# Layer-1 tile pipeline: neighbour and self products moved to separate PSUM banks, ScalarE drains the neighbour part, and the moment step is split

A Trainium2 kernel in raw Bass, reviewed for correctness before it was run.

## The reference

~~~python
import numpy as np
import jax
import jax.numpy as jnp
def _softmax(x, axis=-1):
    return jax.nn.softmax(x, axis=axis)
def _gelu(x):
    return jax.nn.gelu(x, approximate=True)
def _silu(x):
    return jax.nn.silu(x)
def _sigmoid(x):
    return jax.nn.sigmoid(x)
def _layernorm(x, axis=-1, eps=1e-05):
    m = jnp.mean(x, axis=axis, keepdims=True)
    v = jnp.var(x, axis=axis, keepdims=True)
    return (x - m) / jnp.sqrt(v + eps)
def _scatter_add(tgt, idx, src, axis=0):
    return tgt.at[idx].add(src)
def _segment_sum(src, seg, n):
    return jax.ops.segment_sum(src, seg, n)
kernel_name = 'mk_adj_resnorm_d2_adj_r2_5184ae'
def setup_inputs(seed: int=0):
    np.random.seed(seed)
    _w = jnp.asarray
    def _rec_inputs():
        import jax
        import jax.numpy as jnp
        _gk = jax.random.key(seed)
        x = -0.0002928 + 1 * jax.random.normal(jax.random.fold_in(_gk, 1), (4096, 256), jnp.float32)
        _a = jax.random.bernoulli(jax.random.fold_in(_gk, 2), 0.000976562, (4096, 4096))
        adj = _a.astype(jnp.int32)
        return (x, adj)
    x, adj = _rec_inputs()
    def _L0_gnn_setup():
        import jax, jax.numpy as jnp
        import numpy as np
        N = 4096
        D_IN = 256
        D_OUT = 256
        key = jax.random.key(seed)
        k1, k2, k3, k4 = jax.random.split(key, 4)
        node_feats = jax.random.normal(k1, (N, D_IN), dtype=jnp.float32)
        adj_matrix = jax.random.randint(k2, (N, N), 0, 2, dtype=jnp.int32)
        w_self = jax.random.normal(k3, (D_OUT, D_IN), dtype=jnp.float32) * D_IN ** (-0.5)
        w_neigh = jax.random.normal(k4, (D_OUT, D_IN), dtype=jnp.float32) * D_IN ** (-0.5)
        return {'node_feats': node_feats, 'adj_matrix': adj_matrix, 'w_self': w_self, 'w_neigh': w_neigh}
    _L0_gnn_all = _L0_gnn_setup()
    _L0_gnn_in = {k: v for k, v in _L0_gnn_all.items() if k in ('w_self', 'w_neigh')}
    del _L0_gnn_all
    def _L1_gnn_setup():
        import jax, jax.numpy as jnp
        import numpy as np
        N, D_IN, D_OUT = (4096, 256, 256)
        key = jax.random.key(seed)
        ks = jax.random.split(key, 8)
        scale_in = 1.0 / np.sqrt(D_IN)
        scale_cat = 1.0 / np.sqrt(2 * D_OUT)
        return {'x': jax.random.normal(ks[0], (N, D_IN), dtype=jnp.float32), 'adj': jax.random.randint(ks[1], (N, N), 0, 2, dtype=jnp.int32), 'W_self': jax.random.uniform(ks[2], (D_IN, D_OUT), jnp.float32, -scale_in, scale_in), 'b_self': jax.random.uniform(ks[3], (D_OUT,), jnp.float32, -scale_in, scale_in), 'W_nb': jax.random.uniform(ks[4], (D_IN, D_OUT), jnp.float32, -scale_in, scale_in), 'b_nb': jax.random.uniform(ks[5], (D_OUT,), jnp.float32, -scale_in, scale_in), 'W_comb': jax.random.uniform(ks[6], (2 * D_OUT, D_OUT), jnp.float32, -scale_cat, scale_cat), 'b_comb': jax.random.uniform(ks[7], (D_OUT,), jnp.float32, -scale_cat, scale_cat)}
    _L1_gnn_all = _L1_gnn_setup()
    _L1_gnn_in = {k: v for k, v in _L1_gnn_all.items() if k in ('W_self', 'b_self', 'W_nb', 'b_nb', 'W_comb', 'b_comb')}
    del _L1_gnn_all
    return {'x': x, 'adj': adj, 'L0_gnn_w_self': _L0_gnn_in['w_self'], 'L0_gnn_w_neigh': _L0_gnn_in['w_neigh'], 'L1_gnn_W_self': _L1_gnn_in['W_self'], 'L1_gnn_b_self': _L1_gnn_in['b_self'], 'L1_gnn_W_nb': _L1_gnn_in['W_nb'], 'L1_gnn_b_nb': _L1_gnn_in['b_nb'], 'L1_gnn_W_comb': _L1_gnn_in['W_comb'], 'L1_gnn_b_comb': _L1_gnn_in['b_comb']}
def reference(x, adj, L0_gnn_w_self, L0_gnn_w_neigh, L1_gnn_W_self, L1_gnn_b_self, L1_gnn_W_nb, L1_gnn_b_nb, L1_gnn_W_comb, L1_gnn_b_comb):
    import jax
    import jax.numpy as jnp
    def _L0_gnn_ref(node_feats, adj_matrix, w_self, w_neigh):
        import jax, jax.numpy as jnp
        import numpy as np
        N = 4096
        D_IN = 256
        D_OUT = 256
        adj_f = adj_matrix.astype(node_feats.dtype)
        s = adj_f @ node_feats[:, 0]
        has_neigh = jnp.sum(adj_matrix, axis=1) > 0
        s = jnp.where(has_neigh, s, jnp.zeros_like(s))
        neigh_term = s[:, None] * jnp.sum(w_neigh, axis=1)[None, :]
        return jax.nn.relu(node_feats @ w_self.T + neigh_term)
    def _L1_gnn_ref(x, adj, W_self, b_self, W_nb, b_nb, W_comb, b_comb):
        import jax, jax.numpy as jnp
        import numpy as np
        N, D_IN, D_OUT = (4096, 256, 256)
        mask = (adj > 0).astype(x.dtype)
        deg = jnp.sum(mask, axis=1, keepdims=True)
        agg = mask @ x / jnp.maximum(deg, 1.0)
        self_f = x @ W_self + b_self
        nb_f = agg @ W_nb + b_nb
        combined = jnp.concatenate([self_f, nb_f], axis=-1)
        out = combined @ W_comb + b_comb
        return jax.nn.relu(out)
    x = _layernorm(x + _L0_gnn_ref(x, adj, L0_gnn_w_self, L0_gnn_w_neigh), axis=-1)
    x = _layernorm(x + _L1_gnn_ref(x, adj, L1_gnn_W_self, L1_gnn_b_self, L1_gnn_W_nb, L1_gnn_b_nb, L1_gnn_W_comb, L1_gnn_b_comb), axis=-1)
    return x
_drawn_inputs = setup_inputs
def setup_inputs(seed=0):
    import zlib
    import numpy as np
    out = dict(_drawn_inputs(seed))
    spreads = {}
    factors = {'L1_gnn_b_self': 6.279, 'L1_gnn_b_nb': 5.302, 'L1_gnn_b_comb': 3.203}
    for name, (base, spread) in spreads.items():
        noise = np.random.default_rng([zlib.crc32(name.encode()), seed]).standard_normal(out[name].shape)
        drawn = base * np.exp(spread * noise) if base else spread * noise
        out[name] = jnp.asarray(drawn.astype(out[name].dtype))
    for name, factor in factors.items():
        out[name] = (out[name] * factor).astype(out[name].dtype)
    return out
~~~

## The kernel before

This version passed the check below.

Parts that the change does not touch are left out, as marked.

~~~python
from contextlib import ExitStack
import concourse.bass as bass
from concourse import mybir
from concourse.alu_op_type import AluOpType as ALU
ACT = mybir.ActivationFunctionType
F32 = mybir.dt.float32
F16 = mybir.dt.float16
BF16 = mybir.dt.bfloat16
FP8 = mybir.dt.float8e4
AX = mybir.AxisListType
I32 = mybir.dt.int32
U8 = mybir.dt.uint8
P = 128
N = 4096
D = 256
DH = D // P
IW = 512
GROUPS = N // IW
TPG = IW // P
JT = N // P
CT = 2
CHUNKS = JT // CT
SLOTS = 4
EARLY = 3
BEHIND_CHUNK = {0: ["turn 2"], 1: ["turn 3"], 2: ["product 2"], 4: ["product 3"], 6: ["turn 4"],
                7: ["turn 5"], 8: ["product 4"], 10: ["product 5"]}
FOLD_GROUP = 1
AHEAD = 6
RSQRT_SEED = float(0x5F1FFFF9)
RSQRT_GAIN, RSQRT_TERM = 0.703952253, 2.38924456
SCALE = 2.0 ** 11
EPS = 1e-5
ONE_FP8 = 56.0
SREP = 32
BN = 6
RAW_AHEAD = 4
MANTISSA = 23
LAST_GATHER = 2
INV_STEPS = 11
def build(nc, adjT, xtile, xT, xcol, w0T, wnT, wsT, wbT, wc, bcol, bcomb, ident_d, comb_d, sel_d, out):
    with ExitStack() as ctx:
        def sb(name, shape, dt):
            return ctx.enter_context(nc.sbuf_tensor(name, shape, dt))
        def sem(name):
            return ctx.enter_context(nc.semaphore(name))
# ... lines 46 to 58 left out
        x1hl = sb("x1hl", [P, JT * 2 * D], F16)
        ARENA = 7168
        arena = sb("arena", [P, ARENA], F32)
        SLOTW = CT * IW
        stage = [arena[:, k * SLOTW:(k + 1) * SLOTW].bitcast(I32) for k in range(SLOTS)]
        GD = TPG * D
        x0 = arena[:, SLOTS * SLOTW:SLOTS * SLOTW + GD]
        x0T = arena[:, SLOTS * SLOTW + GD:SLOTS * SLOTW + 2 * GD]
        x1s = arena[:, SLOTS * SLOTW + 2 * GD:SLOTS * SLOTW + 3 * GD]
        x1f = [arena[:, k * GD:(k + 1) * GD] for k in range(2)]
        z = [arena[:, 2 * GD + k * GD:3 * GD + k * GD] for k in range(2)]
        x1T = [arena[:, (4 + k) * GD:(5 + k) * GD].bitcast(F16) for k in range(2)]
        selfb = [arena[:, 6 * GD + k * D:6 * GD + (k + 1) * D] for k in range(2)]
        x_early = [part32[:, (GROUPS - 2) * ROW32 + e * GD:(GROUPS - 2) * ROW32 + (e + 1) * GD]
                   for e in range(EARLY)]
        l0_32 = x1hl[:, :].bitcast(F32)
        w0 = sb("w0", [P, DH * D], F32)
        wself_hi, wself_lo = (sb("wself_" + part, [P, DH * D], F16) for part in ("hi", "lo"))
        wnb_hi, wnb_lo, wnb_hi2 = (sb("wnb_" + part, [P, DH * D], F16) for part in ("hi", "lo", "hi2"))
        wmax = sb("wmax", [P, 2], F32)
        wexp = sb("wexp", [P, 2], I32)
        wscale = sb("wscale", [P, 2], F32)
        wunscale = sb("wunscale", [P, 2], F32)
        wnsum = sb("wnsum", [P, D], F32)
        bias3 = sb("bias3", [3, D], BF16)
        ones3 = sb("ones3", [3, P], BF16)
        ident = sb("ident", [P, P], F32)
        ident16 = sb("ident16", [P, P], F16)
# ... lines 87 to 93 left out
        rdeg = sb("rdeg", [P, JT], F32)
        nb_scale = sb("nb_scale", [P, JT], F32)
        stats = sb("stats", [P, TPG * BN], F32)
        mv = sb("mv", [P, TPG * 2], F32)
        ve = sb("ve", [P, TPG], F32)
        sd = sb("sd", [P, TPG], F32)
        r0 = sb("r0", [P, TPG], F32)
        r1 = sb("r1", [P, TPG], F32)
        rt = sb("rt", [P, TPG], F32)
        mv2 = [sb("mv2_%d" % b, [P, TPG * 2], F32) for b in range(2)]
        rstd2 = [sb("rstd2_%d" % b, [P, TPG], F32) for b in range(2)]
        shift = [sb("shift%d" % b, [P, TPG], F32) for b in range(2)]
# ... lines 106 to 120 left out
        def ps(name, banks):
            return ctx.enter_context(nc.psum_tensor(name, [P, banks * 512], F32))
        acc0 = ps("acc0", 2)
        acc1 = ps("acc1", 2)
        work = ps("work", 2)
        psS = ps("psS", 1)
        psX = ps("psX", 1)
        fin = acc1
        names = """w0_in comb_in bias_steps bsum_ready xc_in wn_in ident_in const_in b_in raw_in adj0 adj1 adj2 adj3 x0_in x0T_in ones_set xs_ready
            wprod_ready wprod_taken bias_ready mask_ready l0_ready s_ready srow_ready comb_ready
            comb_taken scol_ready guard_in rdeg_ready pre_ready u_ready st_ready mv_ready ve_ready sd_ready
            r_steps rstd_ready x1s_ready hi_ready lo_ready sum_ready part_ready acc0_ready
            x1f_ready xt_ready x1T_ready agg_ready sum2_ready fin_ready selfb_ready v_ready z_ready st2_ready
            mv2_ready ve2_ready sd2_ready r2_steps rstd2_ready out_ready acc1_ready whole1_ready out_done0 out_done1 prep dmax_ready wmax_ready wsum_ready wscale_steps wscale_ready wparts_ready wmax_sum ident16_ready agg_hi agg_lo nb_scale_ready turned xT_taken l0_taken shift_ready pool_steps last_shift act_out""".split()
        S = {n: sem(n) for n in names}
        adj_in = [S["adj%d" % k] for k in range(SLOTS)]
        x_early_in = [sem("x_early_in%d" % e) for e in range(EARLY)]
        out_done = [S["out_done%d" % k] for k in range(2)]
        block = ctx.enter_context(nc.Block())
        @block.sync
        def _(sp):
            def load(chunk, slot):
                sp.dma_start(stage[slot], adjT[bass.ds(chunk, 1), :, :].rearrange("c p n -> p (c n)")
                             ).then_inc(adj_in[slot], 16)
            for s in range(SLOTS):
                load(s, s)
            with sp.Fori(1, GROUPS * CHUNKS // SLOTS) as m:
                for s in range(SLOTS):
                    sp.wait_ge(S["mask_ready"], m * SLOTS + (s + 1 - SLOTS))
                    load(m * SLOTS + s, s)
            for n, g in enumerate(FINAL_ORDER):
                for h in range(2):
                    if n < GROUPS - 1 or h == 1:
# ... lines 154 to 161 left out
        def _(pool):
# ... lines 163 to 196 left out
            for m in range(1, 3):
# ... lines 198 to 200 left out
                step(nc.gpsimd.tensor_tensor(bacc, bacc, bsum, ALU.add))
            nc.gpsimd.tensor_copy(bias3[:, :], bacc).then_inc(S["bias_ready"], 1)
            for g in range(EARLY, GROUPS):
                if g + 2 < GROUPS:
                    next_xT(g + 2)
                next_x(g)
            def x1_float32(n):
                if n == 0:
                    pool.wait_ge(S["lo_ready"], JT)
                if n >= 2:
                    pool.wait_ge(S["z_ready"], TPG * (n - 1))
                for k in range(TPG):
                    o = (FINAL_ORDER[n] * TPG + k) * 2 * D
                    nc.gpsimd.tensor_tensor(x1f[n % 2][:, k * D:(k + 1) * D], x1hl[:, o:o + D],
                                            x1hl[:, o + D:o + 2 * D], ALU.add).then_inc(S["x1f_ready"], 1)
            taken = [0]
            def link(ins):
# ... lines 218 to 220 left out
            def scale_and_shift(n):
                moments = mv2[n % 2][:, :].rearrange("p (k c) -> p c k", c=2)
                scale = rstd2[n % 2]
                tt, ts = nc.gpsimd.tensor_tensor, nc.gpsimd.tensor_scalar
                pool.wait_ge(S["mv2_ready"], TPG * (n + 1))
                if n >= 2:
                    pool.wait_ge(S["act_out"], TPG * (n - 1))
                link(ts(pve[:, :], moments[:, 1, :], EPS * SCALE * SCALE, None, ALU.add))
                link(ts(pr[:, :].bitcast(I32), pve[:, :].bitcast(I32), -0.5, RSQRT_SEED, ALU.mult, ALU.add))
                link(tt(pu[:, :], pr[:, :], pr[:, :], ALU.mult))
# ... lines 231 to 237 left out
                link(ts(pve[:, :], pve[:, :], 15 / 8, None, ALU.add))
                link(tt(scale[:, :], pr2[:, :], pve[:, :], ALU.mult))
                link(tt(pu[:, :], moments[:, 0, :], scale[:, :], ALU.mult))
                ts(shift[n % 2][:, :], pu[:, :], -1.0, None, ALU.mult).then_inc(S["shift_ready"], 1)
            x1_float32(0)
            x1_float32(1)
# ... lines 244 to 248 left out
        def _(act):
            for g in range(GROUPS):
                if g == GROUPS - 2:
                    act.wait_ge(S["u_ready"], TPG * EARLY)
                if g == GROUPS - 1:
                    act.wait_ge(S["bias_ready"], 1)
                for c in range(CHUNKS):
                    act.wait_ge(adj_in[c % SLOTS], 16 * (g * CHUNKS // SLOTS + c // SLOTS + 1))
                    o = (g * JT + c * CT) * IW
                    nc.scalar.activation(mask8[:, o:o + CT * IW], stage[c % SLOTS], ACT.Sign, saturate=False
                                         ).then_inc(S["mask_ready"], 1)
            def transposed(n):
                for h in range(2):
                    act.wait_ge(S["xt_ready"], 2 * n + h + 1)
                    if n >= 2 and h == 0:
                        act.wait_ge(S["fin_ready"], TPG * (n - 1))
                    if n == 0 and h == 0:
                        act.wait_ge(S["lo_ready"], JT)
                    bank = (psS if h == 0 else psX)[:, :].bitcast(F16)
                    nc.scalar.copy(x1T[n % 2][:, h * 1024:(h + 1) * 1024], bank).then_inc(S["x1T_ready"], 1)
            def sum_high(n, half=None):
                g = FINAL_ORDER[n]
                if n == 2:
                    act.wait_ge(S["whole1_ready"], 1)
                else:
                    act.wait_ge(S["agg_ready"], n + 1 if n < 2 else n + (half or 0))
                nc.scalar.activation(columns_of(sum_parts(g, 0), half), columns_of(sums(g), half), ACT.Copy, scale=2.0 ** -11).then_inc(S["agg_hi"], 1)
            def act_norm(n, tiles):
                if n < GROUPS - 1:
                    act.wait_ge(S["shift_ready"], n + 1)
                else:
                    act.wait_ge(S["last_shift"], 1)
                for k in tiles:
                    nc.scalar.activation(z[n % 2][:, k * D:(k + 1) * D], z[n % 2][:, k * D:(k + 1) * D],
                                         ACT.Identity, bias=shift[n % 2][:, k:k + 1], scale=rstd2[n % 2][:, k:k + 1]
                                         ).then_inc(S["act_out"], 1)
            def self_parts(n, tiles):
                for k in tiles:
                    t = n * TPG + k
                    act.wait_ge(S["fin_ready"], t + 1)
                    if t >= 2:
                        act.wait_ge(S["v_ready"], t - 1)
                    nc.scalar.activation(selfb[t % 2], fin[:, (t % 2) * 512 + D:(t % 2) * 512 + 2 * D],
                                         ACT.Copy, scale=wunscale[:, 0:1]).then_inc(S["selfb_ready"], 1)
            sum_high(0)
            act.wait_ge(S["acc1_ready"], 1)
            nc.scalar.activation(sums(1), acc1[:, :], ACT.Copy, scale=0.5).then_inc(S["whole1_ready"], 1)
            for n in range(GROUPS - 1):
                if n == 0:
                    transposed(0)
                    sum_high(1)
                    sum_high(2)
                if n < GROUPS - 2:
                    self_parts(n, (0, 1))
                    if n >= 1:
                        act_norm(n - 1, range(TPG))
                    transposed(n + 1)
                    self_parts(n, (2, 3))
                    for m in range(3, GROUPS - 1):
                        if SUM_STEPS[m][-1] == n:
                            sum_high(m)
                else:
                    act_norm(n - 1, range(TPG))
                    self_parts(n, (0,))
                    for half in range(2):
                        sum_high(n + 1, half)
                    self_parts(n, (1, 2))
                    transposed(n + 1)
                    self_parts(n, (3,))
            self_parts(GROUPS - 1, range(TPG))
            act_norm(GROUPS - 2, range(TPG))
            act_norm(GROUPS - 1, (2, 3))
        @block.vector
        def _(dve):
            nc.vector.memset(xs[:, :], 0.0).then_inc(S["prep"], 1)
            nc.vector.memset(ones3[:, :], 1.0).then_inc(S["ones_set"], 1)
            nc.vector.memset(ones_r, 1.0).then_inc(S["ones_set"], 1)
            xsv = xs[:, :].rearrange("p (j c) -> p c j", c=SREP)
            dve.wait_ge(S["xc_in"], 16)
            dve.wait_ge(S["prep"], 1)
            nc.vector.tensor_copy(xsv[:, 0, :], xc[:, :]).then_inc(S["prep"], 1)
            dve.wait_ge(S["prep"], 2)
# ... lines 331 to 348 left out
            def take_l0(g, half, bank):
                dve.wait_ge(S["l0_ready"], 2 * g + (half + 1))
                nc.vector.tensor_copy(l0_32[:, bass.ds(g * GD + half * 2 * D, 2 * D)], bank).then_inc(S["l0_taken"], 1)
            take_xT(0)
            take_xT(1)
# ... lines 354 to 372 left out
            def pre_act(g, k):
# ... lines 374 to 376 left out
                nc.vector.scalar_tensor_tensor(out=x1s[:, k * D:(k + 1) * D], in0=wnsum[:, :],
                                               scalar=scol[:, k:k + 1],
                                               in1=l0_32[:, bass.ds(g * GD + k * D, D)],
                                               op0=ALU.mult, op1=ALU.add).then_inc(S["pre_ready"], 1)
            def residual(g, x, k):
                if k == 0 and x is x0:
                    dve.wait_ge(S["x0_in"], g * 16 + (16 - 16 * EARLY))
                dve.wait_ge(S["pre_ready"], g * TPG + k + 1)
                nc.vector.scalar_tensor_tensor(out=x0[:, k * D:(k + 1) * D], in0=x1s[:, k * D:(k + 1) * D],
                                               scalar=0.0, in1=x[:, k * D:(k + 1) * D],
                                               op0=ALU.max, op1=ALU.add).then_inc(S["u_ready"], 1)
            def halves(src, k, value, count, done):
                dve.wait_ge(value, count)
                nc.vector.bn_stats(stats[:, k * BN:(k + 1) * BN], src).then_inc(done, 1)
            def moments(mv, last):
                for k in range(TPG):
                    nc.vector.bn_aggr(mv[:, 2 * k:2 * k + 2], stats[:, k * BN:(k + 1) * BN]).then_inc(last, 1)
            def inv_std(call, mv, rstd, gain, eps, moments_done, count, steps, done):
                at = call * INV_STEPS
                var = mv[:, :].rearrange("p (k c) -> p c k", c=2)[:, 1, :]
                dve.wait_ge(moments_done, count)
                nc.vector.tensor_scalar(ve[:, :], var, eps, None, ALU.add).then_inc(steps, 1)
                dve.wait_ge(steps, at + 1)
                nc.vector.tensor_scalar(r0[:, :].bitcast(I32), ve[:, :].bitcast(I32), -0.5, RSQRT_SEED,
                                        ALU.mult, ALU.add).then_inc(steps, 1)
                nc.vector.tensor_scalar(sd[:, :], ve[:, :], -0.5, None, ALU.mult).then_inc(steps, 1)
                for m, (r, scaled, factor) in enumerate(((r0, r1, 2 * RSQRT_GAIN), (r1, rstd, 1.5 * gain))):
                    at_m = at + 3 + 4 * m
# ... lines 405 to 427 left out
            def normalise(k):
                nc.vector.tensor_scalar(x1s[:, k * D:(k + 1) * D], x0[:, k * D:(k + 1) * D],
                                        mv[:, 2 * k:2 * k + 1], rstd[:, k:k + 1], ALU.subtract, ALU.mult
                                        ).then_inc(S["x1s_ready"], 1)
            def group(g, x, ahead):
                if ahead:
                    take_l0(g + (EARLY - 1), 0, psX[:, :])
                    take_l0(g + (EARLY - 1), 1, psX[:, :])
                degrees(g)
                for k in range(TPG):
                    pre_act(g, k)
                for k in range(TPG):
                    residual(g, x, k)
                for k in range(TPG):
                    halves(x0[:, k * D:(k + 1) * D], k, S["u_ready"], g * TPG + k + 1, S["st_ready"])
                dve.wait_ge(S["dmax_ready"], g + 1)
                dve.wait_ge(S["st_ready"], g * TPG + TPG)
                nc.vector.reciprocal(rdeg[:, bass.ds(g * TPG, TPG)], dmax[:, :]).then_inc(S["rdeg_ready"], 1)
                moments(mv, S["mv_ready"])
                inv_std(g, mv, rstd, SCALE, EPS, S["mv_ready"], g * TPG + TPG, S["r_steps"], S["rstd_ready"])
                dve.wait_ge(S["rstd_ready"], g + 1)
                for k in range(TPG + 2):
                    if k < TPG:
                        normalise(k)
                    if 1 <= k < TPG + 1:
                        high(g, k - 1)
                    if k >= 2:
                        low(g, k - 2)
            def partial(g):
                dve.wait_ge(S["sum_ready"], g - 1)
                nc.vector.tensor_scalar(sums(g), work[:, :], 0.5, None, ALU.mult).then_inc(S["part_ready"], 1)
            def split_weights():
                dve.wait_ge(S["wprod_taken"], 3)
                for c, w in enumerate((wself, wnb)):
                    nc.vector.tensor_reduce(wmax[:, c:c + 1], w, AX.X, ALU.max,
                                            apply_absolute_value=True).then_inc(S["wmax_ready"], 1)
                dve.wait_ge(S["wsum_ready"], 1)
                nc.vector.tensor_scalar(wmax[:, :], work[:, 512:514], 2.0 ** -100, None, ALU.max
# ... lines 466 to 470 left out
                nc.vector.tensor_scalar(wscale[:, :].bitcast(I32), wexp[:, :], -2.0 ** MANTISSA,
                                        (14 + 2 * 127) * 2.0 ** MANTISSA, ALU.mult, ALU.add
                                        ).then_inc(S["wscale_ready"], 1)
                nc.vector.tensor_scalar(wunscale[:, :].bitcast(I32), wexp[:, :], 2.0 ** MANTISSA,
                                        -14 * 2.0 ** MANTISSA, ALU.mult, ALU.add).then_inc(S["wscale_steps"], 1)
                dve.wait_ge(S["wscale_ready"], 1)
# ... lines 477 to 483 left out
                nc.vector.tensor_scalar(wnb_hi2[:, :], wnb_hi[:, :], 2.0 ** -11, None, ALU.mult
                                        ).then_inc(S["wparts_ready"], 1)
            group(0, x_early[0], False)
            group(FOLD_GROUP, x_early[1], True)
            dve.wait_ge(S["wprod_ready"], 2)
            nc.vector.tensor_copy(wself, work[:, 0:512]).then_inc(S["wprod_taken"], 1)
# ... lines 490 to 493 left out
            split_weights()
            group(2, x_early[2], True)
            partial(2)
            with dve.Fori(EARLY, GROUPS - EARLY + 1) as g:
                group(g, x0, True)
                partial(g)
            group(GROUPS - 2, x0, False)
            partial(GROUPS - 2)
            group(GROUPS - 1, x0, False)
            def gather(n, half=None):
                g = FINAL_ORDER[n]
                if n == 0:
                    dve.wait_ge(S["sum_ready"], g - 1)
                    nc.vector.tensor_scalar(sums(g), work[:, :], 0.5, None, ALU.mult).then_inc(S["agg_ready"], 1)
                elif n == 1:
                    dve.wait_ge(S["acc0_ready"], 1)
                    nc.vector.tensor_scalar(sums(g), acc0[:, :], 0.5, None, ALU.mult).then_inc(S["agg_ready"], 1)
                else:
                    dve.wait_ge(S["sum2_ready"], n - 2)
                    if n == 3:
                        dve.wait_ge(S["part_ready"], g - 1)
                    nc.vector.scalar_tensor_tensor(out=columns_of(sums(g), half),
                                                   in0=columns_of((work if n % 2 else acc0)[:, :], half), scalar=0.5,
                                                   in1=columns_of(sums(g), half), op0=ALU.mult, op1=ALU.add
                                                   ).then_inc(S["agg_ready"], 1)
            def sum_low(n, half=None):
                g = FINAL_ORDER[n]
                dve.wait_ge(S["agg_hi"], n + 1 + (half or 0))
                nc.vector.scalar_tensor_tensor(out=columns_of(sum_parts(g, 1), half),
                                               in0=columns_of(sum_parts(g, 0), half), scalar=-2.0 ** 11,
                                               in1=columns_of(sums(g), half), op0=ALU.mult, op1=ALU.add).then_inc(S["agg_lo"], 1)
            def layer1(n, tiles):
                g, zn = FINAL_ORDER[n], z[n % 2]
                for k in tiles:
                    t = n * TPG + k
                    if k == 0 and n >= 2:
                        dve.wait_ge(out_done[n % 2], 32 * (n // 2))
                    if (n, k) == (GROUPS - 2, 1):
                        for half in range(2):
                            gather(n + 1, half)
                        for half in range(2):
                            sum_low(n + 1, half)
                    dve.wait_ge(S["selfb_ready"], t + 1)
                    if t == 0:
                        dve.wait_ge(S["nb_scale_ready"], 1)
                    nc.vector.scalar_tensor_tensor(
                        out=zn[:, k * D:(k + 1) * D], in0=fin[:, (t % 2) * 512:(t % 2) * 512 + D],
                        scalar=nb_scale[:, g * TPG + k:g * TPG + k + 1], in1=selfb[t % 2],
                        op0=ALU.mult, op1=ALU.add).then_inc(S["v_ready"], 1)
                    dve.wait_ge(S["v_ready"], t + 1)
                    dve.wait_ge(S["x1f_ready"], t + 1)
                    nc.vector.scalar_tensor_tensor(
                        out=zn[:, k * D:(k + 1) * D], in0=zn[:, k * D:(k + 1) * D], scalar=0.0,
                        in1=x1f[n % 2][:, k * D:(k + 1) * D], op0=ALU.max, op1=ALU.add
                    ).then_inc(S["z_ready"], 1)
                    halves(zn[:, k * D:(k + 1) * D], k, S["z_ready"], t + 1, S["st2_ready"])
                dve.wait_ge(S["st2_ready"], t + 1)
                if n >= 2:
                    dve.wait_ge(S["shift_ready"], n - 1)
                moments(mv2[n % 2], S["mv2_ready"])
            def last_norm():
                b = (GROUPS - 1) % 2
                zn, mv_, scale = z[b], mv2[b], rstd2[b]
                dve.wait_ge(S["act_out"], TPG * (GROUPS - 2))
                inv_std(0, mv_, scale, 1.0, EPS * SCALE * SCALE, S["mv2_ready"], JT, S["r2_steps"], S["rstd2_ready"])
                dve.wait_ge(S["rstd2_ready"], 1)
                mean = mv_[:, :].rearrange("p (k c) -> p c k", c=2)[:, 0, :]
                nc.vector.scalar_tensor_tensor(out=shift[b][:, :], in0=mean, scalar=-1.0, in1=scale[:, :],
                                               op0=ALU.mult, op1=ALU.mult).then_inc(S["last_shift"], 1)
                for k in range(2):
                    nc.vector.tensor_scalar(zn[:, k * D:(k + 1) * D], zn[:, k * D:(k + 1) * D],
                                            mv_[:, 2 * k:2 * k + 1], scale[:, k:k + 1], ALU.subtract, ALU.mult
                                            ).then_inc(S["out_ready"], 1)
            gather(0)
            dve.wait_ge(S["rdeg_ready"], GROUPS)
            nc.vector.tensor_scalar(nb_scale[:, :], rdeg[:, :], wunscale[:, 1:2], 2.0 ** 12, ALU.mult, ALU.mult
                                    ).then_inc(S["nb_scale_ready"], 1)
            sum_low(0)
            gather(1)
# ... lines 573 to 582 left out
        def _(pe):
            mm = nc.tensor.matmul
            def fold(dst, lhs, rhs0):
                for h in range(DH):
                    for m in range(DH):
                        last = mm(dst[:, h * D:(h + 1) * D], lhs[:, m * D + h * P:m * D + (h + 1) * P],
                                  wc_r[:, (rhs0 + m) * D:(rhs0 + m + 1) * D], start=(m == 0), stop=(m == DH - 1))
                last.then_inc(S["wprod_ready"], 1)
            def fold_weights():
                pe.wait_ge(S["raw_in"], 64)
# ... lines 593 to 595 left out
            def sum_maxima():
                pe.wait_ge(S["wmax_ready"], 2)
                mm(work[:, 512:514], ones_r, wmax[:, :], start=True, stop=True).then_inc(S["wsum_ready"], 1)
            def fold_bias():
                pe.wait_ge(S["wprod_taken"], 2)
                for m in range(2 * DH):
                    last = mm(work[0:3, 0:D], bc_r[:, 3 * m:3 * m + 3], wc_r[:, m * D:(m + 1) * D],
                              start=(m == 0), stop=(m == 2 * DH - 1))
                last.then_inc(S["wprod_ready"], 1)
            def row_sums():
                pe.wait_ge(S["ones_set"], 2)
                pe.wait_ge(S["wn_in"], 16)
                for m in range(DH):
                    last = mm(acc0[:, 0:D], ones_r, wn_r[:, m * D:(m + 1) * D], start=(m == 0), stop=(m == DH - 1))
                last.then_inc(S["wprod_ready"], 1)
            def turn_x(n):
                g, half = n // 2, n % 2
# ... lines 613 to 618 left out
                for h in range(DH):
                    for k in range(2):
                        o = half * 512 + (2 * h + k) * P
                        last = nc.tensor.transpose(work[:, o:o + P], x_early[g][:, (2 * half + k) * D + h * P:
                                                                               (2 * half + k) * D + (h + 1) * P],
                                                   ident[:, :])
                last.then_inc(S["turned"], 1)
            def layer0_products(n):
                g, half = n // 2, n % 2
# ... lines 628 to 637 left out
                for k in range(2):
                    for h in range(DH):
                        o = h * IW + (2 * half + k) * P
                        last = mm(bank[:, k * D:(k + 1) * D], x0T[:, o:o + P],
                                  w0[:, h * D:(h + 1) * D], start=(h == 0), stop=(h == DH - 1))
                last.then_inc(S["l0_ready"], 1)
            def neighbour_sums(g, first, end):
                if g == 0 and first == 0:
# ... lines 646 to 655 left out
                if end == JT:
                    last.then_inc(S["s_ready"], 1)
            def columns(g):
                pe.wait_ge(S["srow_ready"], g + 1)
# ... lines 660 to 665 left out
                for k in range(TPG):
                    last = mm(work[:, 2 * k:2 * k + 2], srow[:, k * P:(k + 1) * P], comb[:, :],
                              start=True, stop=True)
                last.then_inc(S["comb_ready"], 1)
            def aggregate(dst, g, j, start, stop):
                for part in range(2):
                    for h in range(DH):
                        o = (j * 2 + part) * D + h * P
                        last = mm(dst[:, h * IW:(h + 1) * IW], x1hl[:, o:o + P],
                                  mask8[:, (g * JT + j) * IW:(g * JT + j + 1) * IW],
                                  start=(start and part == 0), stop=(stop and part == 1))
                return last
            def open_sum(h, g, tiles):
                last = None
                for k in tiles:
                    pe.wait_ge(S["lo_ready"], TPG * g + k + 1)
                    if h == 0 and g == 0 and k == 0:
                        pe.wait_ge(S["wprod_taken"], 1)
                    j = TPG * g + k
                    last = aggregate((acc0, acc1)[h], h, j, j == 0, j == JT - 1)
                if last is not None and j == JT - 1:
                    last.then_inc(S[("acc0_ready", "acc1_ready")[h]], 1)
            turn_x(0)
            turn_x(1)
# ... lines 690 to 697 left out
            for g in range(GROUPS):
# ... lines 699 to 716 left out
                for j in range(TPG * g):
                    aggregate(dst, g, j, j == 0, False)
                if g == FOLD_GROUP:
                    fold_weights()
                if g + 1 < GROUPS:
                    neighbour_sums(g + 1, 0, AHEAD * CT)
                if g >= 1:
                    for k in range(TPG):
                        pe.wait_ge(S["lo_ready"], TPG * g + k + 1)
                        last = aggregate(dst, g, TPG * g + k, False, g > 1 and k == TPG - 1)
                    if g >= 2:
                        last.then_inc(S["sum_ready"], 1)
                        open_sum(1, g, range(TPG))
                    if g == FOLD_GROUP:
                        fold_bias()
            open_sum(0, GROUPS - 1, range(TPG))
            def turn_x1(n):
                for h in range(2):
                    bank = (psS if h == 0 else psX)[:, :].bitcast(F16)
                    if n >= 1:
                        pe.wait_ge(S["x1T_ready"], 2 * (n - 1) + h + 1)
                    elif h == 0:
                        pe.wait_ge(S["ident16_ready"], 1)
                        pe.wait_ge(S["srow_ready"], GROUPS)
                    for k in range(2):
                        for part in range(2):
                            for f in range(DH):
                                q = (2 * k + part) * DH + f
                                o = ((FINAL_ORDER[n] * TPG + 2 * h + k) * 2 + part) * D + f * P
                                last = nc.tensor.transpose(bank[:, q * P:(q + 1) * P], x1hl[:, o:o + P],
                                                           ident16[:, :])
                    last.then_inc(S["xt_ready"], 1)
            def layer1_products(n, k):
                t = n * TPG + k
                b = (t % 2) * 512
                g = FINAL_ORDER[n]
                if k == 0:
                    pe.wait_ge(S["agg_lo"], n + 1)
                if n == GROUPS - 1 and k == 2:
                    pe.wait_ge(S["agg_lo"], n + 2)
                if t == 0:
                    pe.wait_ge(S["bias_ready"], 1)
                    pe.wait_ge(S["wparts_ready"], 3)
                if t < 2:
                    pe.wait_ge(S["whole1_ready"], 1)
                else:
                    pe.wait_ge(S["v_ready"], t - 1)
                hi, lo = sum_parts(g, 0), sum_parts(g, 1)
                for h in range(DH):
                    o = h * IW + k * P
                    for m, (lhs, rhs) in enumerate(((hi, wnb_hi), (hi, wnb_lo), (lo, wnb_hi2))):
                        mm(fin[:, b:b + D], lhs[:, o:o + P], rhs[:, h * D:(h + 1) * D],
                           start=(h == 0 and m == 0), stop=(h == DH - 1 and m == 2))
                mm(fin[:, b + D:b + 2 * D], ones3[:, :], bias3[:, :], start=True, stop=False)
                if k % 2 == 0:
                    pe.wait_ge(S["x1T_ready"], 2 * n + k // 2 + 1)
                for h in range(DH):
                    for m, (part, rhs) in enumerate(((0, wself_hi), (0, wself_lo), (1, wself_hi))):
                        o = ((2 * k + part) * DH + h) * P
                        last = mm(fin[:, b + D:b + 2 * D], x1T[n % 2][:, o:o + P], rhs[:, h * D:(h + 1) * D],
                                  start=False, stop=(h == DH - 1 and m == 2))
                last.then_inc(S["fin_ready"], 1)
            def sum_rest(m, tiles):
                g = FINAL_ORDER[m]
                for j in tiles:
                    last = aggregate(work if m % 2 else acc0, g, j, j == TPG * (g + 1), j == JT - 1)
                    if j == JT - 1:
                        last.then_inc(S["sum2_ready"], 1)
            turn_x1(0)
            for n in range(GROUPS):
                todo = [(m, j) for m in SUM_STEPS if n in SUM_STEPS[m] for j in share(m, n)]
                if n == SUM_STEPS.get(todo[0][0], [None])[0] if todo else False:
                    m = todo[0][0]
                    pe.wait_ge(S["agg_ready"], m - 2 if m > 3 else 1)
                parts = LAST_GATHER if n == GROUPS - 2 else TPG
                for k in range(TPG):
                    if k == (3 if n == GROUPS - 2 else 2) and n + 1 < GROUPS:
                        turn_x1(n + 1)
                    for m, j in todo[len(todo) * k // parts:len(todo) * (k + 1) // parts]:
                        sum_rest(m, [j])
                    layer1_products(n, k)
FINAL_ORDER = [GROUPS - 1, 0, 1] + list(range(GROUPS - 2, 1, -1))
SUM_STEPS = {3: [0], 4: [1], 5: [2], 6: [3, 4], 7: [5, 6]}
def share(m, n):
    first = TPG * (FINAL_ORDER[m] + 1)
    steps = SUM_STEPS[m]
    i = steps.index(n)
    cut = [first + (JT - first) * q // len(steps) for q in range(len(steps) + 1)]
    return range(cut[i], cut[i + 1])
def kernel(**inputs):
# ... lines 807 to 835 left out
    arrays = {k + "_dram": _np.ascontiguousarray(v) for k, v in arrays.items()}
    nc = _bacc.Bacc("TRN2", target_bir_lowering=False, num_devices=1)
    args = [nc.dram_tensor(k, v.shape, _mybir.dt.from_np(v.dtype), kind="ExternalInput").ap()
            for k, v in arrays.items()]
    out = nc.dram_tensor("out_dram", (GROUPS, P, TPG * D), F32, kind="ExternalOutput").ap()
# ... lines 841 to 844 left out
~~~

## The change

Each layer-1 tile used one PSUM bank for both its neighbour and its self product, alternating banks by tile parity. The new form gives the neighbour product bank 0 of `fin` and the self product bank 1. ScalarE scales the neighbour part into `nb` while the TensorEngine is still building the self part, and VectorE then reads the self part straight from PSUM and adds `nb`. Three of the four `bn_aggr` calls of a group also move ahead of its last tile, which shortens the tail behind that tile.

~~~diff
--- before.py
+++ after.py
@@ -67,9 +67,9 @@
         x1s = arena[:, SLOTS * SLOTW + 2 * GD:SLOTS * SLOTW + 3 * GD]
         x1f = [arena[:, k * GD:(k + 1) * GD] for k in range(2)]
         z = [arena[:, 2 * GD + k * GD:3 * GD + k * GD] for k in range(2)]
         x1T = [arena[:, (4 + k) * GD:(5 + k) * GD].bitcast(F16) for k in range(2)]
-        selfb = [arena[:, 6 * GD + k * D:6 * GD + (k + 1) * D] for k in range(2)]
+        nb = [arena[:, 6 * GD + k * D:6 * GD + (k + 1) * D] for k in range(2)]
         x_early = [part32[:, (GROUPS - 2) * ROW32 + e * GD:(GROUPS - 2) * ROW32 + (e + 1) * GD]
                    for e in range(EARLY)]
         l0_32 = x1hl[:, :].bitcast(F32)
         w0 = sb("w0", [P, DH * D], F32)
@@ -129,9 +129,9 @@
         names = """w0_in comb_in bias_steps bsum_ready xc_in wn_in ident_in const_in b_in raw_in adj0 adj1 adj2 adj3 x0_in x0T_in ones_set xs_ready
             wprod_ready wprod_taken bias_ready mask_ready l0_ready s_ready srow_ready comb_ready
             comb_taken scol_ready guard_in rdeg_ready pre_ready u_ready st_ready mv_ready ve_ready sd_ready
             r_steps rstd_ready x1s_ready hi_ready lo_ready sum_ready part_ready acc0_ready
-            x1f_ready xt_ready x1T_ready agg_ready sum2_ready fin_ready selfb_ready v_ready z_ready st2_ready
+            x1f_ready xt_ready x1T_ready agg_ready sum2_ready fin_ready nb_taken nb_ready v_ready z_ready st2_ready
             mv2_ready ve2_ready sd2_ready r2_steps rstd2_ready out_ready acc1_ready whole1_ready out_done0 out_done1 prep dmax_ready wmax_ready wsum_ready wscale_steps wscale_ready wparts_ready wmax_sum ident16_ready agg_hi agg_lo nb_scale_ready turned xT_taken l0_taken shift_ready pool_steps last_shift act_out""".split()
         S = {n: sem(n) for n in names}
         adj_in = [S["adj%d" % k] for k in range(SLOTS)]
         x_early_in = [sem("x_early_in%d" % e) for e in range(EARLY)]
@@ -281,16 +281,19 @@
                 for k in tiles:
                     nc.scalar.activation(z[n % 2][:, k * D:(k + 1) * D], z[n % 2][:, k * D:(k + 1) * D],
                                          ACT.Identity, bias=shift[n % 2][:, k:k + 1], scale=rstd2[n % 2][:, k:k + 1]
                                          ).then_inc(S["act_out"], 1)
-            def self_parts(n, tiles):
+            def nb_parts(n, tiles):
                 for k in tiles:
                     t = n * TPG + k
-                    act.wait_ge(S["fin_ready"], t + 1)
+                    act.wait_ge(S["nb_ready"], t + 1)
+                    if t == 0:
+                        act.wait_ge(S["nb_scale_ready"], 1)
                     if t >= 2:
                         act.wait_ge(S["v_ready"], t - 1)
-                    nc.scalar.activation(selfb[t % 2], fin[:, (t % 2) * 512 + D:(t % 2) * 512 + 2 * D],
-                                         ACT.Copy, scale=wunscale[:, 0:1]).then_inc(S["selfb_ready"], 1)
+                    row = FINAL_ORDER[n] * TPG + k
+                    nc.scalar.activation(nb[t % 2], fin[:, 0:D],
+                                         ACT.Copy, scale=nb_scale[:, row:row + 1]).then_inc(S["nb_taken"], 1)
             sum_high(0)
             act.wait_ge(S["acc1_ready"], 1)
             nc.scalar.activation(sums(1), acc1[:, :], ACT.Copy, scale=0.5).then_inc(S["whole1_ready"], 1)
             for n in range(GROUPS - 1):
@@ -298,25 +301,25 @@
                     transposed(0)
                     sum_high(1)
                     sum_high(2)
                 if n < GROUPS - 2:
-                    self_parts(n, (0, 1))
+                    nb_parts(n, (0, 1))
                     if n >= 1:
                         act_norm(n - 1, range(TPG))
                     transposed(n + 1)
-                    self_parts(n, (2, 3))
+                    nb_parts(n, (2, 3))
                     for m in range(3, GROUPS - 1):
                         if SUM_STEPS[m][-1] == n:
                             sum_high(m)
                 else:
                     act_norm(n - 1, range(TPG))
-                    self_parts(n, (0,))
+                    nb_parts(n, (0,))
                     for half in range(2):
                         sum_high(n + 1, half)
-                    self_parts(n, (1, 2))
+                    nb_parts(n, (1, 2))
                     transposed(n + 1)
-                    self_parts(n, (3,))
-            self_parts(GROUPS - 1, range(TPG))
+                    nb_parts(n, (3,))
+            nb_parts(GROUPS - 1, range(TPG))
             act_norm(GROUPS - 2, range(TPG))
             act_norm(GROUPS - 1, (2, 3))
         @block.vector
         def _(dve):
@@ -387,10 +390,10 @@
                                                op0=ALU.max, op1=ALU.add).then_inc(S["u_ready"], 1)
             def halves(src, k, value, count, done):
                 dve.wait_ge(value, count)
                 nc.vector.bn_stats(stats[:, k * BN:(k + 1) * BN], src).then_inc(done, 1)
-            def moments(mv, last):
-                for k in range(TPG):
+            def moments(mv, tiles, last):
+                for k in tiles:
                     nc.vector.bn_aggr(mv[:, 2 * k:2 * k + 2], stats[:, k * BN:(k + 1) * BN]).then_inc(last, 1)
             def inv_std(call, mv, rstd, gain, eps, moments_done, count, steps, done):
                 at = call * INV_STEPS
                 var = mv[:, :].rearrange("p (k c) -> p c k", c=2)[:, 1, :]
@@ -442,9 +445,9 @@
                     halves(x0[:, k * D:(k + 1) * D], k, S["u_ready"], g * TPG + k + 1, S["st_ready"])
                 dve.wait_ge(S["dmax_ready"], g + 1)
                 dve.wait_ge(S["st_ready"], g * TPG + TPG)
                 nc.vector.reciprocal(rdeg[:, bass.ds(g * TPG, TPG)], dmax[:, :]).then_inc(S["rdeg_ready"], 1)
-                moments(mv, S["mv_ready"])
+                moments(mv, range(TPG), S["mv_ready"])
                 inv_std(g, mv, rstd, SCALE, EPS, S["mv_ready"], g * TPG + TPG, S["r_steps"], S["rstd_ready"])
                 dve.wait_ge(S["rstd_ready"], g + 1)
                 for k in range(TPG + 2):
                     if k < TPG:
@@ -532,14 +535,18 @@
                         for half in range(2):
                             gather(n + 1, half)
                         for half in range(2):
                             sum_low(n + 1, half)
-                    dve.wait_ge(S["selfb_ready"], t + 1)
-                    if t == 0:
-                        dve.wait_ge(S["nb_scale_ready"], 1)
+                    if k == TPG - 1:
+                        if n >= 2:
+                            dve.wait_ge(S["shift_ready"], n - 1)
+                        dve.wait_ge(S["st2_ready"], t)
+                        moments(mv2[n % 2], range(TPG - 1), S["mv2_ready"])
+                    dve.wait_ge(S["fin_ready"], t + 1)
+                    dve.wait_ge(S["nb_taken"], t + 1)
                     nc.vector.scalar_tensor_tensor(
-                        out=zn[:, k * D:(k + 1) * D], in0=fin[:, (t % 2) * 512:(t % 2) * 512 + D],
-                        scalar=nb_scale[:, g * TPG + k:g * TPG + k + 1], in1=selfb[t % 2],
+                        out=zn[:, k * D:(k + 1) * D], in0=fin[:, 512:512 + D],
+                        scalar=wunscale[:, 0:1], in1=nb[t % 2],
                         op0=ALU.mult, op1=ALU.add).then_inc(S["v_ready"], 1)
                     dve.wait_ge(S["v_ready"], t + 1)
                     dve.wait_ge(S["x1f_ready"], t + 1)
                     nc.vector.scalar_tensor_tensor(
@@ -547,11 +554,9 @@
                         in1=x1f[n % 2][:, k * D:(k + 1) * D], op0=ALU.max, op1=ALU.add
                     ).then_inc(S["z_ready"], 1)
                     halves(zn[:, k * D:(k + 1) * D], k, S["z_ready"], t + 1, S["st2_ready"])
                 dve.wait_ge(S["st2_ready"], t + 1)
-                if n >= 2:
-                    dve.wait_ge(S["shift_ready"], n - 1)
-                moments(mv2[n % 2], S["mv2_ready"])
+                moments(mv2[n % 2], range(TPG - 1, TPG), S["mv2_ready"])
             def last_norm():
                 b = (GROUPS - 1) % 2
                 zn, mv_, scale = z[b], mv2[b], rstd2[b]
                 dve.wait_ge(S["act_out"], TPG * (GROUPS - 2))
@@ -747,34 +752,36 @@
                                                            ident16[:, :])
                     last.then_inc(S["xt_ready"], 1)
             def layer1_products(n, k):
                 t = n * TPG + k
-                b = (t % 2) * 512
                 g = FINAL_ORDER[n]
                 if k == 0:
                     pe.wait_ge(S["agg_lo"], n + 1)
                 if n == GROUPS - 1 and k == 2:
                     pe.wait_ge(S["agg_lo"], n + 2)
                 if t == 0:
                     pe.wait_ge(S["bias_ready"], 1)
                     pe.wait_ge(S["wparts_ready"], 3)
-                if t < 2:
+                if t == 0:
                     pe.wait_ge(S["whole1_ready"], 1)
                 else:
-                    pe.wait_ge(S["v_ready"], t - 1)
+                    pe.wait_ge(S["nb_taken"], t)
                 hi, lo = sum_parts(g, 0), sum_parts(g, 1)
                 for h in range(DH):
                     o = h * IW + k * P
                     for m, (lhs, rhs) in enumerate(((hi, wnb_hi), (hi, wnb_lo), (lo, wnb_hi2))):
-                        mm(fin[:, b:b + D], lhs[:, o:o + P], rhs[:, h * D:(h + 1) * D],
-                           start=(h == 0 and m == 0), stop=(h == DH - 1 and m == 2))
-                mm(fin[:, b + D:b + 2 * D], ones3[:, :], bias3[:, :], start=True, stop=False)
+                        last = mm(fin[:, 0:D], lhs[:, o:o + P], rhs[:, h * D:(h + 1) * D],
+                                  start=(h == 0 and m == 0), stop=(h == DH - 1 and m == 2))
+                last.then_inc(S["nb_ready"], 1)
+                if t > 0:
+                    pe.wait_ge(S["v_ready"], t)
+                mm(fin[:, 512:512 + D], ones3[:, :], bias3[:, :], start=True, stop=False)
                 if k % 2 == 0:
                     pe.wait_ge(S["x1T_ready"], 2 * n + k // 2 + 1)
                 for h in range(DH):
                     for m, (part, rhs) in enumerate(((0, wself_hi), (0, wself_lo), (1, wself_hi))):
                         o = ((2 * k + part) * DH + h) * P
-                        last = mm(fin[:, b + D:b + 2 * D], x1T[n % 2][:, o:o + P], rhs[:, h * D:(h + 1) * D],
+                        last = mm(fin[:, 512:512 + D], x1T[n % 2][:, o:o + P], rhs[:, h * D:(h + 1) * D],
                                   start=False, stop=(h == DH - 1 and m == 2))
                 last.then_inc(S["fin_ready"], 1)
             def sum_rest(m, tiles):
                 g = FINAL_ORDER[m]
~~~

## The check

The check is the build for the chip, then a run in the instruction-level simulator with its race detector on. The run must end, and the outputs must be finite and agree with the reference within bounds. The ways it can end:

A. it passes
B. a data race: two accesses to the same memory (SBUF, PSUM or DRAM) that nothing orders, a PSUM bank conflict among them
C. a semaphore race: a wait that different increments can meet, or an increment or clear that is not ordered with a wait and can change what the wait sees
D. deadlock or hang: instructions wait on each other for ever, whether the build finds the cycle, the simulator stops, or the run times out
E. NaN or inf turns up in an output or on the way
F. wrong values: finite, but they differ from the reference by more than the check allows
G. a read of memory that was never written or still holds another tile's data, or an access out of bounds
H. the build refuses the kernel: no space, an operand or instruction that the hardware rules do not allow, or a check of the builder such as low-precision accumulation
I. the chip stops the program with an error

## The review, before the run

**PSUM bank 0 (`fin[:, 0:D]`).** The PE writes it and ACT reads it; DVE no longer touches it.
- ACT reads tile t after `act.wait_ge(S["nb_ready"], t + 1)`, and the increment sits on the last of the six neighbour matmuls.
- The PE overwrites it for tile t after `pe.wait_ge(S["nb_taken"], t)`, so tile t-1 has been read. Tile 0 waits for `whole1_ready`, the last read of `acc1`.

**PSUM bank 1 (`fin[:, 512:512 + D]`).** The PE writes it and DVE reads it.
- DVE waits for `fin_ready` at t+1. The PE waits for `v_ready` at t before the bias matmul opens the next group.
- Tile 0 is covered by the same `whole1_ready` wait, since that copy read both banks.
- The Trainium skill's page on PSUM says two engines may not touch one bank and quadrant at once. ACT on bank 0 and DVE on bank 1 keep apart.
- Each bank holds one accumulation group at a time, so no `start=True` can clear another group's bits.

**`nb[t % 2]`.**
- ACT writes after `v_ready` at t-1, so DVE has read tile t-2. DVE reads after `nb_taken` at t+1.
- The buffer lies at arena 6144..6656, the start of `x1s`. ACT's first write follows its own `lo_ready` wait for `JT` in `transposed(0)`, so `x1s` is finished even though ACT no longer waits for `fin_ready` here.

**Orderings ACT used to get from `fin_ready`.**
- Reuse of `x1T` keeps its explicit wait, `TPG * (n - 1)` on `fin_ready`.
- On the PE, `sum_parts` are read only by the neighbour matmuls, which `nb_ready` covers.

**Scales.**
- `nb_scale` moves to ACT, with `nb_scale_ready` awaited at t = 0. Its column `FINAL_ORDER[n] * TPG + k` equals the old one.
- `wunscale[:, 0:1]` is now a DVE operand. The same instruction writes both columns, and DVE already reads column 1 for `nb_scale`, so no weaker order appears.
- The sum is still neighbour × `nb_scale` + self (bias included) × `wunscale`, differing only in rounding.

**Split moments.**
- At k = 3, `st2_ready` at t covers the `halves` of tiles 0..2. The last call waits for t+1.
- Each group gives 3 + 1 = 4 increments of `mv2_ready`, so Pool's `TPG * (n + 1)` and the final `JT` = 32 stay exact. Pool cannot start after three.
- The wait for `shift_ready` at n-1 now precedes the first overwrite of `mv2[n % 2]`. It needs Pool's work on group n-2, which depends on nothing in group n.

**Deadlock, the doubtful place.** The PE now runs less far ahead: self(t) needs v(t-1), and neighbour(t) needs ACT's drain of t-1.
- At n = 0, ACT finishes `transposed(0)` and the first sums. PE neighbour(0) and self(0) run, ACT drains 0, DVE makes v(0), and PE self(1) proceeds. `turn_x1(1)` at k = 2 then feeds `transposed(1)`, after ACT has drained tiles 0 and 1.
- At n = 6, t = 24..27, ACT drains 24 and then waits for the gather. The gather needs `sum2_ready` = 5, which the PE raises at k = 1 before products(25).
- Neighbour(25) needs only `nb_taken` = 25, and self(25) needs `v_ready` = 25, which DVE raises before the gather.
- After `sum_high`, ACT drains 25 and 26. Self(26) needs v(25), which follows the gather and `sum_low`; those get `agg_hi` 8 and 9.
- `turn_x1(7)` at k = 3 follows products(26), and ACT reaches `transposed(7)` after draining 26. No cycle.
- `act_norm(n - 1)` waits on `shift_ready` at n, which needs only finished group n-1.

**Build.** One extra semaphore makes about 87. The DVE op has one PSUM input, and dtypes and widths are unchanged. Both shown callers of `moments` take the new argument.

Least trust: the PE/ACT/DVE interleaving at n = 6, with the omitted DVE driver lines around `layer1`. `layer1` must be called once per group with all four tiles, which the old unconditional four-tile `moments` already required.

A 93%, B 2%, C 1%, D 2%, E 0.3%, F 1%, G 0.3%, H 0.3%, I 0.1%.

Forecast: A.

## The result

The version passed the check.

## An earlier try

An earlier version of this change failed with a data race:

~~~text
PsumBankConflict: PSUM bank conflict (core 0): Activation READ(acc1) and the earlier PE WRITE(acc1) both use PSUM bank 2, partitions 0-31, and nothing orders them: the earlier instruction is PE instruction #1208 and engine Activation is only synchronized with PE instructions through #1201. Two engines may not access one 2048-byte PSUM bank within the same 32-partition quadrant at the same time, reads included and whether or not their bytes overlap (here partitions 0-127 on PE and 0-127 on Activation): the bank is one single-ported RAM per partition and the hardware does not arbitrate. On trn2 the NEFF runs to completion and NRT reports TRAINIUM_NC_ERROR_TYPE_PSUM_COLLISION (NRT_EXEC_COMPLETED_WITH_ERR, code 1004), a colliding read can return corrupted data and a colliding Activation or DVE write is mostly dropped; measured for every pairing of a PE write, an Activation read or write and a DVE read or write in one block, clean across quadrants and across banks. Order the two with a semaphore wait, or put them on different banks. (neuron-cc's scheduler fences such pairs, in a pass concourse does not run; Tile serializes the accesses to each PSUM bank.)
[cut]
~~~

From that version to this one:

~~~diff
--- before.py
+++ after.py
@@ -285,19 +285,19 @@
             def nb_parts(n, tiles):
                 for k in tiles:
                     t = n * TPG + k
                     act.wait_ge(S["nb_ready"], t + 1)
                     if t == 0:
                         act.wait_ge(S["nb_scale_ready"], 1)
                     if t >= 2:
                         act.wait_ge(S["v_ready"], t - 1)
                     row = FINAL_ORDER[n] * TPG + k
-                    nc.scalar.activation(nb[t % 2], fin[:, (t % 2) * 512:(t % 2) * 512 + D],
+                    nc.scalar.activation(nb[t % 2], fin[:, 0:D],
                                          ACT.Copy, scale=nb_scale[:, row:row + 1]).then_inc(S["nb_taken"], 1)
             sum_high(0)
             act.wait_ge(S["acc1_ready"], 1)
             nc.scalar.activation(sums(1), acc1[:, :], ACT.Copy, scale=0.5).then_inc(S["whole1_ready"], 1)
             for n in range(GROUPS - 1):
                 if n == 0:
                     transposed(0)
                     sum_high(1)
                     sum_high(2)
@@ -538,19 +538,19 @@
                             sum_low(n + 1, half)
                     if k == TPG - 1:
                         if n >= 2:
                             dve.wait_ge(S["shift_ready"], n - 1)
                         dve.wait_ge(S["st2_ready"], t)
                         moments(mv2[n % 2], range(TPG - 1), S["mv2_ready"])
                     dve.wait_ge(S["fin_ready"], t + 1)
                     dve.wait_ge(S["nb_taken"], t + 1)
                     nc.vector.scalar_tensor_tensor(
-                        out=zn[:, k * D:(k + 1) * D], in0=fin[:, (t % 2) * 512 + D:(t % 2 + 1) * 512],
+                        out=zn[:, k * D:(k + 1) * D], in0=fin[:, 512:512 + D],
                         scalar=wunscale[:, 0:1], in1=nb[t % 2],
                         op0=ALU.mult, op1=ALU.add).then_inc(S["v_ready"], 1)
                     dve.wait_ge(S["v_ready"], t + 1)
                     dve.wait_ge(S["x1f_ready"], t + 1)
                     nc.vector.scalar_tensor_tensor(
                         out=zn[:, k * D:(k + 1) * D], in0=zn[:, k * D:(k + 1) * D], scalar=0.0,
                         in1=x1f[n % 2][:, k * D:(k + 1) * D], op0=ALU.max, op1=ALU.add
                     ).then_inc(S["z_ready"], 1)
                     halves(zn[:, k * D:(k + 1) * D], k, S["z_ready"], t + 1, S["st2_ready"])
@@ -747,45 +747,46 @@
                         for part in range(2):
                             for f in range(DH):
                                 q = (2 * k + part) * DH + f
                                 o = ((FINAL_ORDER[n] * TPG + 2 * h + k) * 2 + part) * D + f * P
                                 last = nc.tensor.transpose(bank[:, q * P:(q + 1) * P], x1hl[:, o:o + P],
                                                            ident16[:, :])
                     last.then_inc(S["xt_ready"], 1)
             def layer1_products(n, k):
                 t = n * TPG + k
-                b = (t % 2) * 512
                 g = FINAL_ORDER[n]
                 if k == 0:
                     pe.wait_ge(S["agg_lo"], n + 1)
                 if n == GROUPS - 1 and k == 2:
                     pe.wait_ge(S["agg_lo"], n + 2)
                 if t == 0:
                     pe.wait_ge(S["bias_ready"], 1)
                     pe.wait_ge(S["wparts_ready"], 3)
-                if t < 2:
+                if t == 0:
                     pe.wait_ge(S["whole1_ready"], 1)
                 else:
-                    pe.wait_ge(S["v_ready"], t - 1)
+                    pe.wait_ge(S["nb_taken"], t)
                 hi, lo = sum_parts(g, 0), sum_parts(g, 1)
                 for h in range(DH):
                     o = h * IW + k * P
                     for m, (lhs, rhs) in enumerate(((hi, wnb_hi), (hi, wnb_lo), (lo, wnb_hi2))):
-                        last = mm(fin[:, b:b + D], lhs[:, o:o + P], rhs[:, h * D:(h + 1) * D],
+                        last = mm(fin[:, 0:D], lhs[:, o:o + P], rhs[:, h * D:(h + 1) * D],
                                   start=(h == 0 and m == 0), stop=(h == DH - 1 and m == 2))
                 last.then_inc(S["nb_ready"], 1)
-                mm(fin[:, b + D:b + 2 * D], ones3[:, :], bias3[:, :], start=True, stop=False)
+                if t > 0:
+                    pe.wait_ge(S["v_ready"], t)
+                mm(fin[:, 512:512 + D], ones3[:, :], bias3[:, :], start=True, stop=False)
                 if k % 2 == 0:
                     pe.wait_ge(S["x1T_ready"], 2 * n + k // 2 + 1)
                 for h in range(DH):
                     for m, (part, rhs) in enumerate(((0, wself_hi), (0, wself_lo), (1, wself_hi))):
                         o = ((2 * k + part) * DH + h) * P
-                        last = mm(fin[:, b + D:b + 2 * D], x1T[n % 2][:, o:o + P], rhs[:, h * D:(h + 1) * D],
+                        last = mm(fin[:, 512:512 + D], x1T[n % 2][:, o:o + P], rhs[:, h * D:(h + 1) * D],
                                   start=False, stop=(h == DH - 1 and m == 2))
                 last.then_inc(S["fin_ready"], 1)
             def sum_rest(m, tiles):
                 g = FINAL_ORDER[m]
                 for j in tiles:
                     last = aggregate(work if m % 2 else acc0, g, j, j == TPG * (g + 1), j == JT - 1)
                     if j == JT - 1:
                         last.then_inc(S["sum2_ready"], 1)
             turn_x1(0)
~~~

## Why

**The place the earlier try decides.** ACT drains the neighbour product while the PE builds the self product of the same tile.
- The failed version put both products in one bank, columns `b:b + D` and `b + D:b + 2 * D`. ACT's wait on `nb_ready` orders it only behind the last neighbour matmul.
- The tool reported an ACT read of `acc1` in bank 2 against PE #1208, with ACT synchronised only through #1201. After the `nb_ready` increment the PE issues one bias matmul and six self matmuls, which is seven. That fits the gap from 1201 to 1208, if only matmuls are numbered there.
- `acc0` takes banks 0 and 1, so bank 2 is the first bank of `fin`. The columns were disjoint, but the bank was shared.
- The passing version writes the neighbour part to `fin[:, 0:D]` and the self part to `fin[:, 512:512 + D]`. The overlap in time remains, but it now spans two banks.

**Reuse, now that the banks no longer alternate.** Each bank is written again at every tile, so each needs a one-tile handshake.
- Bank 0: `pe.wait_ge(S["nb_taken"], t)` holds neighbour(t) until ACT has drained tile t-1.
- Bank 1: `if t > 0: pe.wait_ge(S["v_ready"], t)` holds self(t) until DVE has read tile t-1.
- The earlier wait, `v_ready` at t-1, covered only tile t-2. Kept with fixed banks, it would let the PE write while ACT or DVE could still read tile t-1 (not run).
- At t = 0, `whole1_ready` covers both banks, because that ACT copy read all of `acc1`.

**`nb[t % 2]`.** It still alternates. ACT waits for `v_ready` at t-1, so tile t-2 has been consumed. DVE waits for `nb_taken` at t+1.

**Progress with the tighter handshake.**
- For n below 6, the PE calls `turn_x1(n + 1)` at k = 2, before the products of tiles 2 and 3. ACT reaches `transposed(n + 1)` after draining tiles 0 and 1. Moving the turn behind the products of k = 3 would hang: neighbour(3) would wait for ACT to drain tile 2, and ACT would sit earlier in its code, waiting on `xt_ready` (not run).
- At n = 6, the PE raises the fifth `sum2_ready` at k = 1 before product 25. ACT has drained tile 24 before it waits in `sum_high(7, half)` for `agg_ready` 7 and 8. Six earlier gathers gave 6, and the two halves give 7 and 8.
- DVE's `sum_low` halves wait for `agg_hi` 8 and 9, which ACT raises before it drains tile 25. The `v_ready` of 25 that self(25) needs comes from tile 24, ahead of the gather in DVE order.

**Split moments.**
- Three calls come after `st2_ready` at t with k = 3, and one after t+1. That makes four increments per group, so Pool's `TPG * (n + 1)` and the final `JT` hold.
- The `shift_ready` wait moved up with the first three calls. Left at the end, it would no longer stand before those calls. The `out_done` wait at k = 0 for group n-2 may already keep them behind Pool's read of `mv2[n % 2]`, but the store lines that would show it are left out (not run).

**Numbers.** The sum is the same two scaled products, and the neighbour scale column is the same row index as before.

**Not settled.** No run leaves out either new wait alone, so the evidence does not show that each is necessary. The driver lines around `layer1` are left out, and no timing is shown.

## On a chip

The Trainium skill's page on PSUM reports accesses by two engines to different banks as clean on trn2, which supports the new layout. No chip run of this kernel is shown, so ScalarE's rounding of the neighbour part and any gain in time stay open.

## The review in hindsight

The forecast was right. The deciding step was listing writer and reader per bank: PE and ACT on bank 0, PE and DVE on bank 1, each with its own release (`nb_taken` at t, `v_ready` at t). The earlier try failed exactly where a bank had a PE writer and an ACT reader at once.

The review states the separation as "ACT on bank 0 and DVE on bank 1 keep apart". The overlap that mattered most was PE writing bank 1 while ACT reads bank 0; the per-bank lists close it, but no sentence says so. The deadlock counts at n = 6 hold when recounted.

## What to carry to other kernels

When a consumer is released in the middle of a tile, so that it reads one product while the TensorEngine makes the next, check that the two products lie in different PSUM banks. Disjoint columns of one bank still conflict in any 32-partition quadrant that both engines touch, reads included. When alternating buffers become fixed ones, recount each release: a wait that covered tile t-2 must now cover tile t-1, and the code order of every engine must be walked again for cycles.
